# A change to a kernel

A Trainium2 kernel in raw Bass. Each change is traced through the code before it is run; then its result is given, and at the end why.

## The inputs

From the reference program:

~~~python
kernel_name = 'mk_adj_ffn_d1_adj_r2_925aa3'
_drawn_inputs = setup_inputs
def setup_inputs(seed: int=0):
    np.random.seed(seed)
    _w = jnp.asarray
    def _rec_inputs():
        import jax
        import jax.numpy as jnp
        _gk = jax.random.key(seed)
        x = -0.0003929 + 0.9999 * jax.random.normal(jax.random.fold_in(_gk, 1), (64, 128, 256), jnp.float32)
        _a = jax.random.bernoulli(jax.random.fold_in(_gk, 2), 0.0625, (128, 128))
        _a = jnp.logical_or(_a, jnp.swapaxes(_a, -1, -2))
        _a = jnp.logical_or(_a, jnp.eye(128, dtype=bool))
        _af = _a.astype(jnp.float32)
        _af = _af * jax.random.uniform(jax.random.fold_in(_gk, 3), (128, 128), jnp.float32, 0.05, 1)
        adj = _af
        return (x, adj)
    x, adj = _rec_inputs()
    def _L0_gnn_setup():
        import jax, jax.numpy as jnp
        import numpy as np
        B, N, F_IN, F_OUT = (16, 1024, 256, 256)
        key = jax.random.key(seed)
        k1, k2, k3 = jax.random.split(key, 3)
        x = jax.random.normal(k1, (B, N, F_IN), dtype=jnp.float32)
        adj = jax.random.uniform(k2, (N, N), dtype=jnp.float32)
        bound = np.sqrt(6.0 / F_OUT)
        weight = jax.random.uniform(k3, (F_IN, F_OUT), dtype=jnp.float32, minval=-bound, maxval=bound)
        bias = jnp.zeros((F_OUT,), dtype=jnp.float32)
        return {'x': x, 'adj': adj, 'weight': weight, 'bias': bias}
    _L0_gnn_all = _L0_gnn_setup()
    _L0_gnn_in = {k: v for k, v in _L0_gnn_all.items() if k in ('weight', 'bias')}
    del _L0_gnn_all
    def _L0_ffn_setup():
        import jax, jax.numpy as jnp
        import numpy as np
        D_MODEL = 256
        NUM_EXPERTS = 8
        TOP_K = 2
        FFN_MULT = 2
        HIDDEN = FFN_MULT * D_MODEL
        BATCH, SEQ = (4, 1024)
        key = jax.random.key(seed)
        k_x, k_g, k_bg, k_w1, k_w3, k_w2 = jax.random.split(key, 6)
        sd = 1.0 / np.sqrt(D_MODEL).astype(np.float32)
        sh = 1.0 / np.sqrt(HIDDEN).astype(np.float32)
        return {'x': jax.random.normal(k_x, (BATCH, SEQ, D_MODEL), dtype=jnp.float32), 'Wg': jax.random.normal(k_g, (D_MODEL, NUM_EXPERTS), dtype=jnp.float32) * sd, 'bg': jax.random.normal(k_bg, (NUM_EXPERTS,), dtype=jnp.float32) * 0.01, 'W1': jax.random.normal(k_w1, (NUM_EXPERTS, D_MODEL, HIDDEN), dtype=jnp.float32) * sd, 'W3': jax.random.normal(k_w3, (NUM_EXPERTS, D_MODEL, HIDDEN), dtype=jnp.float32) * sd, 'W2': jax.random.normal(k_w2, (NUM_EXPERTS, HIDDEN, D_MODEL), dtype=jnp.float32) * sh}
    _L0_ffn_all = _L0_ffn_setup()
    _L0_ffn_in = {k: v for k, v in _L0_ffn_all.items() if k in ('Wg', 'bg', 'W1', 'W3', 'W2')}
    del _L0_ffn_all
    return {'x': x, 'adj': adj, 'L0_gnn_weight': _L0_gnn_in['weight'], 'L0_gnn_bias': _L0_gnn_in['bias'], 'L0_ffn_Wg': _L0_ffn_in['Wg'], 'L0_ffn_bg': _L0_ffn_in['bg'], 'L0_ffn_W1': _L0_ffn_in['W1'], 'L0_ffn_W3': _L0_ffn_in['W3'], 'L0_ffn_W2': _L0_ffn_in['W2']}
def setup_inputs(seed=0):
    import zlib
    import numpy as np
    out = dict(_drawn_inputs(seed))
    spreads = {'L0_gnn_bias': (0.0, 0.1)}
    factors = {}
    for name, (base, spread) in spreads.items():
        noise = np.random.default_rng([zlib.crc32(name.encode()), seed]).standard_normal(out[name].shape)
        drawn = base * np.exp(spread * noise) if base else spread * noise
        out[name] = jnp.asarray(drawn.astype(out[name].dtype))
    for name, factor in factors.items():
        out[name] = (out[name] * factor).astype(out[name].dtype)
    return out
~~~

## The kernel

This version passes the check below. Parts that the changes do not touch are left out, as marked.

~~~python
from contextlib import ExitStack
import concourse.bass as bass
from concourse import mybir
ALU = mybir.AluOpType
ACT = mybir.ActivationFunctionType
F32 = mybir.dt.float32
F16 = mybir.dt.float16
BF16 = mybir.dt.bfloat16
I32 = mybir.dt.int32
U32 = mybir.dt.uint32
AX_X = mybir.AxisListType.X
P = 128
EPS = 1e-5
class Steps:
    def __init__(self, engine, semaphore):
        self.engine, self.semaphore, self.at, self.done = engine, semaphore, 0, 0
    def mark(self, instruction):
        instruction.then_inc(self.semaphore, 1)
        self.done += 1
    def wait(self):
        self.engine.wait_ge(self.semaphore, self.at + self.done)
    def link(self, instruction):
        self.mark(instruction)
        self.wait()
    def restart(self, at):
        self.at, self.done = at, 0
def build(nc, x, adj, gnn_w, gnn_b, wg, bg, w1, w3, w2, out):
    B, N, D = x.shape
    E, _, HID = w1.shape
    T = B * N
    TOP = 2
    assert N == P and D == 2 * P and HID == 4 * P and T % (4 * P) == 0
    KC = D // P
    HC = HID // P
    G = 4
    NG = T // (G * P)
    TILE = 2 * P
    NT = T * TOP // TILE + E - 1
    NTP = NT + 1
    REGION = T + TILE
    ROW = D + 8
    TOKEN, MARGIN, FIRST = D, D + 1, D + 2
    PIECE = KC * HID
    SLOT = 3 * PIECE
    PER_GROUP = G * P * TOP // TILE
    LEAD = 7
    ROUTED = LEAD - 1
    EARLY = ROUTED * PER_GROUP - (E - 1)
    PER_STEP = 2
    SQUARES, CUTS = 4, 4
    PAIR = 2
    FIRST_CUT = SQUARES
    assert HC * D == PIECE and PAIR * SQUARES == E and PAIR * CUTS == E and FIRST_CUT + CUTS == LEAD + 1
    INTERLEAVED = PER_STEP * (NG - 2 - LEAD)
    assert (NG - LEAD) % 2 == 1 and INTERLEAVED < EARLY and (NT - EARLY) % 2 == 0
    DVE_PIECES = 5
    LOW_MADE = {0: DVE_PIECES - 1, 1: DVE_PIECES, 3: DVE_PIECES + 1, 4: DVE_PIECES + 2, 5: DVE_PIECES + 3}
    X_SCALE = 2.0 ** 11
    DVE_LINKS = {"cut": 36, "tiles": 36}
    ROUTER = 4
    DOWN = (5, 7)
    TURN = 6
    SUM = 7
    tokens_in = x.rearrange("b n d -> (b n) d")
    routed = nc.dram_tensor("routed", (E * REGION + TILE, ROW), F32).ap()
    with ExitStack() as ctx:
        def sb(name, shape, dt):
            return ctx.enter_context(nc.sbuf_tensor(name, shape, dt))
        def sem(name):
            return ctx.enter_context(nc.semaphore(name))
        bank = [ctx.enter_context(nc.psum_tensor(f"bank{i}", [P, 512], F32)) for i in range(8)]
        ident32 = sb("ident32", [P, P], F32)
        ident16 = sb("ident16", [P, P], F16)
        before = sb("before", [P, P], BF16)
# ... lines 75 to 162 left out
        tanh = sb("tanh", [P, 2, 2], F32)
        gate = sb("gate", [P, 2, 2], F32)
        adj_loaded = sem("adj_loaded")
        bias_loaded = sem("bias_loaded")
# ... lines 167 to 226 left out
        w_low_pool = sem("w_low_pool")
        w_scaled_pool = sem("w_scaled_pool")
        counts_ready = sem("counts_ready")
        pad_at_ready = sem("pad_at_ready")
        tiles_ready = sem("tiles_ready")
        x_turned = sem("x_turned")
        xt_ready = sem("xt_ready")
        own_ready = sem("own_ready")
        gate_ready = sem("gate_ready")
        scale_step = sem("scale_step")
        table_step = sem("table_step")
        sum_taken = sem("sum_taken")
        margin_ready = sem("margin_ready")
        tanh_ready = sem("tanh_ready")
        up_ready = sem("up_ready")
        silu_ready = sem("silu_ready")
        hid_ready = sem("hid_ready")
        hid_high = sem("hid_high")
        hid_low = sem("hid_low")
        down_ready = sem("down_ready")
        y_ready = sem("y_ready")
        def phase1_steps(engine, step, between, steps=None):
            def pairs(n0, n1, kind):
                base = steps.at + steps.done if steps is not None else 0
                with engine.Fori(0, (n1 - n0) // 2) as i:
                    for k in range(2):
                        if steps is not None:
                            steps.restart(i * (2 * DVE_LINKS[kind]) + (base + k * DVE_LINKS[kind]))
                        step(i * 2 + (n0 + k), (n0 + k) % 2, kind)
                        assert steps is None or steps.done == DVE_LINKS[kind], (kind, steps.done)
                if steps is not None:
                    steps.restart(base + (n1 - n0) * DVE_LINKS[kind])
            for n in range(SQUARES):
                step(n, n % 2, "squares")
            step(SQUARES, SQUARES % 2, "scales")
            pairs(FIRST_CUT + 1, LEAD, "cut")
            step(LEAD, LEAD % 2, "cut")
            between()
            step(LEAD + 1, (LEAD + 1) % 2, "tiles")
            step(LEAD + 2, (LEAD + 2) % 2, "tiles")
            pairs(LEAD + 3, NG - 2, "tiles")
            step(NG - 2, (NG - 2) % 2, "tiles")
            step(NG - 1, (NG - 1) % 2, "last")
            step(NG, NG % 2, "end")
        def early(n, par, k):
            return (n - (LEAD + 1)) * PER_STEP + k, ((par - (LEAD + 1)) * PER_STEP + k) % 2
        def tiles_after(engine, tile, after={}):
            for i in range(INTERLEAVED, EARLY):
                tile(i, i % 2)
                if i in after:
                    after[i]()
            with engine.Fori(0, (NT - EARLY) // 2 - 1) as i:
                for k in range(2):
                    tile(i * 2 + (EARLY + k), (EARLY + k) % 2)
            tile(NT - 2, (NT - 2) % 2)
            tile(NT - 1, (NT - 1) % 2)
        def is_first(n, k=1):
            return isinstance(n, int) and n < k
        block = ctx.enter_context(nc.Block())
        @block.sync
        def _(sp):
            sp.dma_start(adj_sb[:, :], adj).then_inc(adj_loaded, 16)
            sp.dma_start(bias_row[:, 0, :], gnn_b.rearrange("(a d) -> a d", a=1)).then_inc(bias_loaded, 16)
            sp.dma_start(xg[:, 0, :, :], tokens_in[0:G * P, :].rearrange("(t p) d -> p t d", p=P)
                         ).then_inc(x_loaded[0], 16)
            sp.dma_start(gw_sb[:, :, :], gnn_w.rearrange("(c p) d -> p c d", p=P)).then_inc(gnn_loaded, 16)
            sp.dma_start(wg_sb[:, :, :], wg.rearrange("(c p) e -> p c e", p=P)).then_inc(router_loaded, 16)
            sp.dma_start(bg_sb[:, :], bg.partition_broadcast(P)).then_inc(router_loaded, 16)
            sp.dma_start(xg[:, 1, :, :], tokens_in[G * P:2 * G * P, :].rearrange("(t p) d -> p t d", p=P)
                         ).then_inc(x_loaded[1], 16)
            def load_weights(n):
                for e in range(n * PAIR, (n + 1) * PAIR):
                    for j, (w, c) in enumerate(((w1, KC), (w3, KC), (w2, HC))):
                        at = (e + 1) * SLOT + j * PIECE
                        sp.dma_start(weights[:, at:at + PIECE].rearrange("p (c h) -> p c h", c=c),
                                     w[e].rearrange("(c p) h -> p c h", p=P)).then_inc(w_loaded[n], 16)
            sp.wait_ge(bias_cut_ready, 1)
            for j in range(3):
                sp.dma_start(bias3[j:j + 1, :], bias_cut[:, j, :]).then_inc(bias_moved, 16)
            load_weights(0)
            def load_tile(i, par):
                if not is_first(i, 2):
                    sp.wait_ge(x_turned, i - 1)
                    sp.wait_ge(margin_ready, i - 1)
                at = sp.value_load(tile_row[0:1, bass.ds(i, 1)], min_val=0, max_val=E * REGION)
                sp.dma_start(xr[:, par, :, :],
                             routed[bass.ds(at, TILE), :].rearrange("(c p) w -> p c w", p=P)
                             ).then_inc(rows_loaded[par], 16)
            def step(n, par, kind):
                if kind != "end":
                    sp.wait_ge(h1_done, (n + 1) * G)
                    sp.dma_start(out[bass.ds(n * (G * P), G * P), :].rearrange("(t p) d -> p t d", p=P),
                                 h1[:, par, :, :]).then_inc(h1_stored[par], 16)
                    if not (isinstance(n, int) and n + 2 >= NG):
                        sp.dma_start(xg[:, par, :, :], tokens_in[bass.ds((n + 2) * (G * P), G * P), :].rearrange(
                            "(t p) d -> p t d", p=P)).then_inc(x_loaded[par], 16)
                if kind == "squares" and n + 1 < SQUARES:
                    load_weights(n + 1)
                if kind == "tiles":
# ... lines 326 to 328 left out
            def first_tiles():
                sp.wait_ge(tiles_ready, 1)
                for par in range(2):
                    sp.wait_ge(scattered[par], 16 * TOP * G * ((ROUTED + 1 - par) // 2))
                load_tile(0, 0)
                load_tile(1, 1)
# ... lines 335 to 346 left out
            sp.wait_ge(tiles_ready, 2)
            with sp.Fori(0, (NT - EARLY) // 2) as i:
                for k in range(2):
                    load_tile(i * 2 + (EARLY + k), (EARLY + k) % 2)
        @block.gpsimd
        def _(pool):
            steps = Steps(pool, pool_step)
            nc.gpsimd.memset(ident32[:, :], 0.0)
            nc.gpsimd.memset(ident16[:, :], 0.0)
# ... lines 356 to 375 left out
            nc.gpsimd.iota(pad_rows[:, :, TOKEN].bitcast(I32), pattern=[[P, 2]], base=T,
                           channel_multiplier=1).then_inc(consts_ready, 1)
            pool.wait_ge(consts_ready, 1)
            pool.dma_start(routed[E * REGION:E * REGION + TILE, :].rearrange("(c p) w -> p c w", p=P),
                           pad_rows[:, :, :]).then_inc(blank_stored, 16)
            pool.dma_start(out[T:T + TILE, :].rearrange("(c p) d -> p c d", p=P),
                           pad_rows[:, :, 0:D]).then_inc(dump_stored, 16)
            def low_parts(n, par):
                for t in range(G):
                    pool.wait_ge(high_ready, n * G + t + 1)
                    nc.gpsimd.tensor_tensor(rows16[:, par, t, D:2 * D], xn2[:, par, t, :], rows16[:, par, t, 0:D],
                                            ALU.subtract).then_inc(low_ready, 1)
            def scatter(n, par):
                pool.wait_ge(low_ready, (n + 1) * G)
                pool.wait_ge(places_ready, n + 1)
                pool.sem_inc(pool_passed)
                for t in range(G):
                    for k in range(TOP):
                        pool.indirect_dma_start(
                            routed, bass.IndirectOffsetOnAxis(ap=slot_index[:, par, k, t:t + 1], axis=0),
                            rows[:, par, t, :], None).then_inc(scattered[par], 16)
            def low_weights(n):
                e = (n - FIRST_CUT) * PAIR + 1
                piece = weights[:, bass.ds((e + 1) * SLOT + 2 * PIECE, PIECE)]
                pool.wait_ge(w_high, (n - FIRST_CUT + 1) * 3 * PAIR)
                pool.sem_inc(pool_passed)
                nc.gpsimd.tensor_tensor(piece, piece, w_scale[:, 0:1].to_broadcast([P, PIECE]), ALU.mult
                                        ).then_inc(w_scaled_pool, 1)
                pool.wait_ge(w_scaled_pool, n - FIRST_CUT + 1)
                pool.sem_inc(pool_passed)
                nc.gpsimd.tensor_tensor(halves[:, bass.ds(e * (2 * SLOT) + 5 * PIECE, PIECE)], piece,
                                        halves[:, bass.ds(e * (2 * SLOT) + 4 * PIECE, PIECE)], ALU.subtract
                                        ).then_inc(w_low_pool, 1)
            def add(i, par):
                pool.wait_ge(y_ready, i + 1)
                if not is_first(i):
                    pool.wait_ge(y_added, i * 32)
                pool.sem_inc(pool_passed)
                for c in range(2):
                    pool.indirect_dma_start(
                        out, bass.IndirectOffsetOnAxis(ap=target[:, par, c:c + 1], axis=0),
                        y[:, par, c, :], None, compute_op=ALU.add).then_inc(y_added, 16)
            def step(n, par, kind):
                if kind == "tiles":
                    low_parts(n - 1, 1 - par)
                    if is_first(n, LEAD + 2):
                        scatter(n - 2, par)
                    else:
                        i, tile_par = early(n, par, 0)
                        add(i - 1, 1 - tile_par)
                    scatter(n - 1, 1 - par)
                    add(*early(n, par, 0))
                    return
                if kind == "last":
                    low_parts(n - 1, 1 - par)
                    return
                if kind == "end":
                    low_parts(n - 1, 1 - par)
                    scatter(n - 2, par)
                    scatter(n - 1, 1 - par)
                    add(INTERLEAVED - 1, (INTERLEAVED - 1) % 2)
                    return
                if not is_first(n):
                    low_parts(n - 1, 1 - par)
# ... lines 440 to 443 left out
            def stored(groups):
                pool.wait_ge(dump_stored, 16)
                for par in range(2):
                    pool.wait_ge(h1_stored[par], 16 * groups // 2)
            phase1_steps(pool, step, lambda: stored(ROUTED))
            tiles_after(pool, add, {EARLY - 1: lambda: stored(NG)})
            pool.wait_ge(y_added, NT * 32)
        @block.scalar
        def _(act):
            act.wait_ge(degree_sum, 1)
            nc.scalar.activation(degree[:, 2:3], degree[:, 1:2], ACT.Sqrt).then_inc(degree_root, 1)
            def root(n, which, ready, done):
                act.wait_ge(ready, n + 1)
                nc.scalar.activation(std[:, which, :], mean_var[:, which, :, 1], ACT.Sqrt).then_inc(done, 1)
            def normalise1(n, par, tiles=range(G)):
                act.wait_ge(norm1_ready, n + 1)
                for t in tiles:
                    nc.scalar.activation(xn[:, par, t, :], xg[:, par, t, :], ACT.Identity,
                                         bias=shift[:, 0, t:t + 1], scale=inv_std[:, 0, t:t + 1]
                                         ).then_inc(xn_ready, 1)
            def turn_x(i, par):
                act.wait_ge(x_turned, i + 1)
                nc.scalar.copy(xt[:, par, :, :, :].rearrange("p a c s -> p (a c s)"),
                               bank[TURN][:, :].bitcast(F16)).then_inc(xt_ready, 1)
            def tile(i, par, turn_next=True, between=lambda hc: None):
                def high(hc):
                    act.wait_ge(hid_ready, i * HC + hc + 1)
                    nc.scalar.copy(hh[:, par, 0, hc, :], hid[:, hc, :]).then_inc(hid_high, 1)
                if not is_first(i, 2):
                    act.wait_ge(down_ready, i - 1)
                for hc in range(HC):
                    act.wait_ge(up_ready, i * HC + hc + 1)
                    if not (is_first(i) and hc < 2):
                        act.wait_ge(hid_ready, i * HC + hc - 1)
                    nc.scalar.activation(silu[:, hc % 2, :], bank[hc][:, 0:TILE], ACT.Silu,
                                         scale=silu_scale[:, 0:1]).then_inc(silu_ready, 1)
                    if hc >= 1:
                        high(hc - 1)
                    between(hc)
                high(HC - 1)
                if turn_next and not (isinstance(i, int) and i == NT - 1):
                    turn_x(i + 1, 1 - par)
                act.wait_ge(margin_ready, i + 1)
                nc.scalar.activation(tanh[:, par, :], margin[:, par, :], ACT.Tanh, scale=0.5).then_inc(tanh_ready, 1)
            def load_silu(times):
                if not is_first(times):
                    act.wait_ge(silu_loaded, times)
                nc.scalar.activation(silu_of_one[:, :], ones[:, 0:1], ACT.Silu).then_inc(silu_loaded, 1)
            def take_z(n, t):
                act.wait_ge(z_ready, n * G + t + 1)
                if not (is_first(n) and t < 2):
                    act.wait_ge(gnn_ready, n * G + t - 1)
                nc.scalar.copy(zt[:, t % 2, :], bank[t % 2][:, 0:D]).then_inc(zt_ready, 1)
            def take_rows(n, half):
                act.wait_ge(rows_turned, 2 * n + half + 1)
                if not is_first(n):
                    act.wait_ge(logits_ready, 2 * n)
                nc.scalar.copy(rows_t[:, half, :, :, :, :].rearrange("p t a c n -> p (t a c n)"),
                               bank[half][:, :].bitcast(F16)).then_inc(rows_taken[half], 1)
            def normalise2(n, par, tiles=range(G)):
                act.wait_ge(norm2_ready, n + 1)
                if not is_first(n, 2):
                    act.wait_ge(low_ready, (n - 1) * G)
                for t in tiles:
                    nc.scalar.activation(xn2[:, par, t, :], h1[:, par, t, :], ACT.Identity,
                                         bias=shift[:, 1, t:t + 1], scale=inv_std[:, 1, t:t + 1]
                                         ).then_inc(xn2_ready, 1)
            def high_parts(n, par, tiles=range(G)):
                if not is_first(n, 2):
                    act.wait_ge(scattered[par], (n - par) * (8 * TOP * G))
                for t in tiles:
                    act.wait_ge(xn2_ready, n * G + t + 1)
                    nc.scalar.copy(rows16[:, par, t, 0:D], xn2[:, par, t, :]).then_inc(high_ready, 1)
            def square_weights(n, pieces):
                if not pieces:
                    return
                act.wait_ge(w_loaded[n], 48 * PAIR)
                if n >= 1:
                    act.wait_ge(squares_summed, n)
                for k, j in pieces:
                    at = (n * PAIR + k + 1) * SLOT + j * PIECE
                    nc.scalar.activation(squares[:, k, j * PIECE:(j + 1) * PIECE], weights[:, at:at + PIECE],
                                         ACT.Square).then_inc(squares_act, 1)
            def cut_weights(n, pieces):
                for piece in pieces:
                    e, j = (n - FIRST_CUT) * PAIR + piece // 3, piece % 3
                    if piece != 2:
                        act.wait_ge(w_low, (n - FIRST_CUT) * DVE_PIECES + LOW_MADE[piece])
                    elif not is_first(n, FIRST_CUT + 1):
                        act.wait_ge(w_low_pool, n - FIRST_CUT)
                    nc.scalar.activation(halves[:, bass.ds(e * (2 * SLOT) + j * 2 * PIECE, PIECE)],
                                         weights[:, bass.ds((e + 1) * SLOT + j * PIECE, PIECE)],
                                         ACT.Identity, scale=w_scale[:, 0:1]).then_inc(w_high, 1)
# ... lines 537 to 539 left out
            def lead_step(n, par, kind):
                def cut(*pieces):
                    if kind in ("scales", "cut"):
                        cut_weights(n, pieces)
                def square(of, *pieces):
                    if kind == of and n >= 1:
                        square_weights(n - 1, pieces)
                take_z(n, 0)
# ... lines 548 to 579 left out
            def step(n, par, kind):
                if kind == "last":
                    take_z(n, 0)
                    take_z(n, 1)
# ... lines 584 to 598 left out
                elif kind == "tiles":
                    def fill(hc):
                        if hc == 0:
                            high_parts(n - 1, 1 - par, range(2))
                        elif hc < HC - 1:
                            if not is_first(n, LEAD + 2):
                                normalise2(n - 1, 1 - par, [hc + 1])
                            high_parts(n - 1, 1 - par, [hc + 1])
# ... lines 607 to 620 left out
                    tile(*early(n, par, 1), False, lambda hc: normalise1(n + 1, 1 - par, [hc]))
                else:
                    lead_step(n, par, kind)
            phase1_steps(act, step, lambda: None)
            tiles_after(act, tile)
        @block.vector
        def _(dve):
# ... lines 628 to 647 left out
            dve.wait_ge(adj_turned, 1)
            nc.vector.tensor_scalar(adj_t[:, :], bank[TURN][:, 0:P], degree[:, 1:2], None, ALU.mult
                                    ).then_inc(setup_ready, 1)
            def stats_of(which, ready):
                for t in range(G):
                    mark(nc.vector.bn_aggr(mean_var[:, which, t, :], stats[:, which, t, :]))
                steps.wait()
                nc.vector.tensor_scalar(mean_var[:, which, :, 1], mean_var[:, which, :, 1], EPS, None, ALU.add
                                        ).then_inc(ready, 1)
            def statistics1(n, par):
                dve.wait_ge(x_loaded[par], ((n - par) * 8) + 16)
                for t in range(G):
                    mark(nc.vector.bn_stats(stats[:, 0, t, :], xg[:, par, t, :]))
                steps.wait()
                dve.sem_inc(dve_passed)
                stats_of(0, stats1_ready)
            def inverse(n, which, std_ready, ready, scale):
                dve.wait_ge(std_ready, n + 1)
                link(nc.vector.reciprocal(inv_std[:, which, :], std[:, which, :]))
                if scale != 1.0:
                    link(nc.vector.tensor_scalar(inv_std[:, which, :], inv_std[:, which, :], scale, None, ALU.mult))
                nc.vector.scalar_tensor_tensor(shift[:, which, :], mean_var[:, which, :, 0], -1.0,
                                               inv_std[:, which, :], ALU.mult, ALU.mult).then_inc(ready, 1)
            def residual(n, par, tiles=range(G)):
                if not is_first(n, 2):
                    dve.wait_ge(h1_stored[par], (n - par) * 8)
                for t in tiles:
                    dve.wait_ge(gnn_ready, n * G + t + 1)
                    nc.vector.tensor_tensor(h1[:, par, t, :], bank[2 + t % 2][:, 0:D], xg[:, par, t, :], ALU.add
                                            ).then_inc(h1_done, 1)
                    if t >= 1:
                        dve.wait_ge(h1_done, n * G + t)
                        mark(nc.vector.bn_stats(stats[:, 1, t - 1, :], h1[:, par, t - 1, :]))
                if G - 1 not in tiles:
                    return
                dve.wait_ge(h1_done, n * G + G)
                mark(nc.vector.bn_stats(stats[:, 1, G - 1, :], h1[:, par, G - 1, :]))
# ... lines 685 to 687 left out
            def take_rows(n):
                dve.wait_ge(rows_turned, 2 * n + 2)
                if not is_first(n):
                    dve.wait_ge(logits_ready, 2 * n)
                nc.vector.tensor_copy(rows_t[:, 1, :, :, :, :].rearrange("p t a c n -> p (t a c n)"),
                                      bank[1][:, :].bitcast(F16)).then_inc(rows_taken[1], 1)
            def route(n, par):
                dve.wait_ge(logits_ready, 2 * (n + 1))
                nc.vector.scalar_tensor_tensor(
                    logits[:, :, :], bank[ROUTER][:, 0:G * E].rearrange("p (t e) -> p t e", t=G), logit_scale[:, 0:1],
                    bg_sb[:, :].unsqueeze(1).to_broadcast([P, G, E]), ALU.mult, ALU.add).then_inc(logits_taken, 1)
                dve.wait_ge(logits_taken, n + 1)
# ... lines 700 to 728 left out
            def places(n, par):
                dve.wait_ge(before_ready, n + 1)
                link(nc.vector.tensor_tensor(place[:, :, :],
                                             bank[ROUTER][:, 0:G * E].rearrange("p (t e) -> p t e", t=G),
                                             region_of[:, :].unsqueeze(1).to_broadcast([P, G, E]), ALU.add))
                for k in range(TOP):
                    mark(nc.vector.tensor_tensor(place_of[:, k, :, :], onehot[:, k, :, :], place[:, :, :], ALU.mult))
                steps.wait()
                link(nc.vector.tensor_reduce(slot_of[:, :, :], place_of[:, :, :, :], AX_X, ALU.add))
                nc.vector.tensor_copy(slot_index[:, par, :, :], slot_of[:, :, :]).then_inc(places_ready, 1)
            def wg_largest():
                dve.wait_ge(wg_summed, 1)
                nc.vector.tensor_reduce(wg_norm[:, 0:1], bank[ROUTER][:, 0:KC * E], AX_X, ALU.max
                                        ).then_inc(wg_max_taken, 1)
                dve.wait_ge(wg_max_taken, 1)
                nc.vector.tensor_scalar(wg_norm[:, 1:2], wg_norm[:, 0:1], 1.05, 2.0 ** -60, ALU.mult, ALU.max
                                        ).then_inc(wg_norm_ready, 1)
            def powers(one, root, low, inverse_of_low):
                one.link(nc.vector.tensor_scalar(low.bitcast(I32), root.bitcast(I32), 0x7F800000, None,
                                                 ALU.bitwise_and))
                one.link(nc.vector.tensor_scalar(inverse_of_low.bitcast(I32), low.bitcast(I32), 0x7F800000, None,
                                                 ALU.bitwise_xor))
# ... lines 751 to 772 left out
            def low_weights(n, pieces):
                for piece in pieces:
                    e, j = (n - FIRST_CUT) * PAIR + piece // 3, piece % 3
                    dve.wait_ge(w_high, e * 3 + (j + 1))
                    nc.vector.scalar_tensor_tensor(
                        halves[:, bass.ds(e * (2 * SLOT) + (2 * j + 1) * PIECE, PIECE)],
                        weights[:, bass.ds((e + 1) * SLOT + j * PIECE, PIECE)], w_scale[:, 0:1],
                        halves[:, bass.ds(e * (2 * SLOT) + 2 * j * PIECE, PIECE)], ALU.mult, ALU.subtract
                    ).then_inc(w_low, 1)
            table = Steps(dve, table_step)
            def shared_out(c0, c1, number):
                n = c1 - c0
                table.link(nc.vector.tensor_tensor(upto[:, :, :], up_to[:, :, :],
                                                   number[:, :].unsqueeze(1).to_broadcast([P, E, E]), ALU.mult))
                table.link(nc.vector.tensor_reduce(ends[:, :], upto[:, :, :], AX_X, ALU.add))
                table.link(nc.vector.tensor_tensor(
                    past[:, 0:n, :], tile_no[:, 0:n].unsqueeze(2).to_broadcast([P, n, E]),
                    ends[:, :].unsqueeze(1).to_broadcast([P, n, E]), ALU.is_ge))
# ... lines 791 to 806 left out
            def counted(times, dst, rounding):
                dve.wait_ge(counts_ready, times)
                table.link(nc.vector.tensor_copy(count[:, :], bank[ROUTER if times == 2 else SUM][:, 0:E]))
                if times == 2:
                    table.link(nc.vector.tensor_tensor(expert_tmp[:, 0, :], count[:, :], region_of[:, :], ALU.add))
                    nc.vector.tensor_copy(pad_at[:, :], expert_tmp[:, 0, :]).then_inc(pad_at_ready, 1)
                table.link(nc.vector.tensor_scalar(count_i[:, 0, :], count[:, :], float(rounding), None, ALU.add))
                table.link(nc.vector.tensor_scalar(count_i[:, 1, :], count_i[:, 0, :], TILE.bit_length() - 1, None,
                                                   ALU.logical_shift_right))
                table.link(nc.vector.tensor_copy(dst[:, :], count_i[:, 1, :]))
            def early_table():
                counted(1, full, 0)
                shared_out(0, EARLY, full)
                located(0, EARLY, full, 0.0)
                table.mark(nc.vector.memset(first[:, E:E + 1], 0.0))
                table.link(nc.vector.tensor_tensor(expert_tmp[:, 0, :], full[:, :], ends[:, :], ALU.subtract))
                table.link(nc.vector.tensor_scalar(expert_tmp[:, 1, :], expert_tmp[:, 0, :], float(EARLY), 0.0,
                                                   ALU.add, ALU.max))
                table.link(nc.vector.tensor_tensor(first[:, 0:E], expert_tmp[:, 1, :], full[:, :], ALU.min))
            def late_table():
                counted(2, whole, TILE - 1)
                table.mark(nc.vector.tensor_tensor(left[:, :], whole[:, :], first[:, 0:E], ALU.subtract))
                table.link(nc.vector.tensor_tensor(coef[:, :], whole[:, :], first[:, 1:E + 1], ALU.subtract))
                shared_out(EARLY, NT, left)
            def read_meta(i, par):
                dve.wait_ge(rows_loaded[par], (i - par) * 8 + 16)
                if not is_first(i, 2):
                    dve.wait_ge(y_added, (i - 1) * 32)
                nc.vector.tensor_copy(target[:, par, :], xr[:, par, :, TOKEN].bitcast(I32))
                nc.vector.tensor_scalar(own[:, par, :], xr[:, par, :, FIRST], tile_expert[:, bass.ds(i, 1)], 2.0,
                                        ALU.is_equal, ALU.mult).then_inc(own_ready, 1)
                dve.wait_ge(own_ready, i + 1)
                nc.vector.scalar_tensor_tensor(margin[:, par, :], own[:, par, :], 1.0, xr[:, par, :, MARGIN],
                                               ALU.subtract, ALU.mult).then_inc(margin_ready, 1)
            def tile(i, par, midway=lambda: None, before_y=lambda: None):
                def low(hc):
                    dve.wait_ge(hid_high, i * HC + hc + 1)
                    nc.vector.tensor_tensor(hh[:, par, 1, hc, :], hid[:, hc, :], hh[:, par, 0, hc, :],
                                            ALU.subtract).then_inc(hid_low, 1)
                for hc in range(HC):
                    if hc == 2:
                        midway()
                    if hc == HC - 1:
                        read_meta(i, par)
                    dve.wait_ge(silu_ready, i * HC + hc + 1)
                    if not is_first(i):
                        dve.wait_ge(hid_low, (i - 1) * HC + hc + 1)
                    nc.vector.scalar_tensor_tensor(hid[:, hc, :], bank[hc][:, TILE:2 * TILE], up_scale[:, 0:1],
                                                   silu[:, hc % 2, :], ALU.mult, ALU.mult).then_inc(hid_ready, 1)
                    if hc >= 1:
                        low(hc - 1)
                low(HC - 1)
                before_y()
                if not is_first(i):
                    scale_y(i - 1, 1 - par)
                dve.wait_ge(tanh_ready, i + 1)
                nc.vector.tensor_scalar(gate[:, par, :], tanh[:, par, :], 1.0, y_scale[:, 0:1], ALU.add, ALU.mult
                                        ).then_inc(gate_ready, 1)
            def scale_y(i, par):
                dve.wait_ge(gate_ready, i + 1)
                dve.wait_ge(down_ready, i + 1)
                for c in range(2):
                    last = nc.vector.tensor_scalar(y[:, par, c, :], bank[DOWN[par]][:, c * D:(c + 1) * D],
                                                   gate[:, par, c:c + 1], None, ALU.mult)
                last.then_inc(y_ready, 1)
            dve.wait_ge(consts_ready, 1)
            statistics1(0, 0)
            inverse(0, 0, std1_ready, norm1_ready, 1.0)
            def lead_step(n, par, kind):
                def low(*pieces):
                    if kind in ("scales", "cut"):
                        low_weights(n, pieces)
                def square(k):
                    if kind not in ("squares", "scales") or n == 0:
                        return
                    dve.wait_ge(w_loaded[n - 1], 48 * PAIR)
                    if n >= 2:
                        dve.wait_ge(squares_summed, n - 1)
                    end = ((n - 1) * PAIR + k + 2) * SLOT
                    piece = weights[:, end - PIECE:end]
                    nc.vector.tensor_tensor(squares[:, k, SLOT - PIECE:SLOT], piece, piece, ALU.mult
                                            ).then_inc(squares_dve, 1)
                statistics1(n + 1, 1 - par)
                if not is_first(n, 2):
                    route(n - 2, par)
                inverse(n + 1, 0, std1_ready, norm1_ready, 1.0)
# ... lines 893 to 904 left out
                if kind == "scales":
                    dve.wait_ge(squares_summed, SQUARES)
                    nc.vector.tensor_reduce(norm[:, 0:1], bank[SUM][:, :], AX_X, ALU.max).then_inc(sum_taken, 1)
                    dve.wait_ge(sum_taken, 1)
                    nc.vector.tensor_scalar(norm[:, 1:2], norm[:, 0:1], 1.05, 2.0 ** -60, ALU.mult, ALU.max
                                            ).then_inc(norm_ready, 1)
                else:
                    square(1)
                if is_first(n):
                    cut_router()
                else:
                    take_rows(n - 1)
                if kind == "scales":
# ... lines 918 to 920 left out
            def step(n, par, kind):
                if kind == "last":
                    inverse(n - 1, 1, std2_ready, norm2_ready, X_SCALE)
                    residual(n, par)
# ... lines 925 to 931 left out
                elif kind == "tiles":
# ... lines 933 to 942 left out
                    tile(*early(n, par, 1), midway=lambda: places(n - 1, 1 - par))
                else:
                    lead_step(n, par, kind)
            def table_and_route():
                early_table()
                route(LEAD - 1, (LEAD - 1) % 2)
            def last_places():
                places(NG - 1, (NG - 1) % 2)
            def tile_or_first(i, par):
                tile(i, par, midway=last_places if is_first(i, INTERLEAVED + 1) else lambda: None)
            phase1_steps(dve, step, table_and_route, steps)
            tiles_after(dve, tile_or_first, {
                INTERLEAVED: late_table,
                INTERLEAVED + 1: lambda: located(EARLY, NT, coef, first[:, 0:1])})
            scale_y(NT - 1, (NT - 1) % 2)
        @block.tensor
        def _(pe):
            pe.wait_ge(consts_ready, 1)
            pe.wait_ge(adj_half, 1)
            nc.tensor.transpose(bank[TURN][:, 0:P], adj_sb[:, :], ident32[:, :]).then_inc(adj_turned, 1)
            pe.wait_ge(wg_squared, 1)
            nc.tensor.matmul(bank[ROUTER][:, 0:KC * E], ones[:, :], wg_squares[:, :, :].rearrange("p c e -> p (c e)"),
                             start=True, stop=True).then_inc(wg_summed, 1)
            pe.wait_ge(setup_ready, 1)
            def z(n, par, t):
                pe.wait_ge(xn_ready, n * G + t + 1)
                for c in range(KC):
                    mm = nc.tensor.matmul(bank[t % 2][:, c * P:(c + 1) * P], xn[:, par, t, c * P:(c + 1) * P],
                                          adj_t[:, :], start=True, stop=True)
                mm.then_inc(z_ready, 1)
            def gnn(n, t):
                pe.wait_ge(zt_ready, n * G + t + 1)
                if not (is_first(n) and t < 2):
                    pe.wait_ge(h1_done, n * G + t - 1)
                if is_first(n) and t == 0:
                    pe.wait_ge(gnn_loaded, 16)
                    pe.wait_ge(bias_moved, 48)
                o = bank[2 + t % 2][:, 0:D]
                nc.tensor.matmul(o, ones[0:3, :], bias3[:, :], start=True, stop=False)
                for c in range(KC):
                    mm = nc.tensor.matmul(o, zt[:, t % 2, c * P:(c + 1) * P], gw_sb[:, c, :],
                                          start=False, stop=(c == KC - 1))
                mm.then_inc(gnn_ready, 1)
            def turn_rows(n, par, half):
                pe.wait_ge(low_ready, n * G + 2 * half + 2)
                o = bank[half][:, :].bitcast(F16)
                for t in range(2):
                    for part in range(2):
                        for c in range(KC):
                            at = ((t * 2 + part) * KC + c) * P
                            mm = nc.tensor.transpose(o[:, at:at + P], rows16[:, par, 2 * half + t,
                                                                             part * D + c * P:part * D + (c + 1) * P],
                                                     ident16[:, :])
                mm.then_inc(rows_turned, 1)
            def router(n, half):
                pe.wait_ge(rows_taken[half], n + 1)
                if half == 0:
                    if is_first(n):
                        pe.wait_ge(wg_ready, 1)
                    else:
                        pe.wait_ge(places_ready, n)
                for t in range(2):
                    at = (2 * half + t) * E
                    terms = [(c, a, b) for c in range(KC) for a, b in ((0, 0), (0, 1), (1, 0))]
                    for j, (c, a, b) in enumerate(terms):
                        mm = nc.tensor.matmul(bank[ROUTER][:, at:at + E], rows_t[:, half, t, a, c, :], wg16[:, b, c, :],
                                              start=(j == 0), stop=(j == len(terms) - 1))
                mm.then_inc(logits_ready, 1)
            def picks_before(n, par):
                pe.wait_ge(picks_ready, n + 1)
                o = bank[ROUTER]
                nc.tensor.matmul(o[:, 0:G * E], before[:, :], picks[:, :, :].rearrange("p t e -> p (t e)"),
                                 start=True, stop=False)
                for t in range(G - 1):
                    nc.tensor.matmul(o[:, (t + 1) * E:G * E], ones[:, :],
                                     picks[:, t, :].unsqueeze(1).to_broadcast([P, G - 1 - t, E]),
                                     start=False, stop=False)
                nc.tensor.matmul(o[:, 0:G * E], ones[:, :], running[:, par, :].unsqueeze(1).to_broadcast([P, G, E]),
                                 start=False, stop=True).then_inc(before_ready, 1)
            def sum_squares(n):
                for k in range(PAIR):
                    pe.wait_ge(squares_act, (n * PAIR + k + 1) * 2)
                    pe.wait_ge(squares_dve, n * PAIR + k + 1)
                    for j in range(SLOT // 512):
                        mm = nc.tensor.matmul(bank[SUM][:, :], ones[:, :], squares[:, k, j * 512:(j + 1) * 512],
                                              start=(n == 0 and k == 0 and j == 0),
                                              stop=(n == SQUARES - 1 and k == PAIR - 1 and j == SLOT // 512 - 1))
                mm.then_inc(squares_summed, 1)
            def counts(groups, in_bank):
                pe.wait_ge(running_ready, groups)
                pe.wait_ge(places_ready, groups)
                nc.tensor.matmul(bank[in_bank][:, 0:E], ones[:, :], running[:, groups % 2, :], start=True, stop=True
                                 ).then_inc(counts_ready, 1)
            def turn_x(i, par):
                pe.wait_ge(rows_loaded[par], (i - par) * 8 + 16)
                if not is_first(i):
                    pe.wait_ge(xt_ready, i)
                o = bank[TURN][:, :].bitcast(F16)
                for c in range(2):
                    for part in range(2):
                        for k in range(KC):
                            at = (part * KC + k) * TILE + c * P
                            mm = nc.tensor.transpose(o[:, at:at + P],
                                                     xr16[:, par, c, part * D + k * P:part * D + (k + 1) * P],
                                                     ident16[:, :])
                mm.then_inc(x_turned, 1)
            def weights_of(i):
                return pe.value_load(tile_weights[0:1, bass.ds(i, 1)], min_val=0, max_val=(E - 1) * 2 * SLOT)
            def down(i, par):
                w = weights_of(i)
                pe.wait_ge(hid_low, (i + 1) * HC)
                if not is_first(i, 2):
                    pe.wait_ge(y_ready, i - 1)
                for c in range(2):
                    terms = [(hc, a, b) for hc in range(HC) for a, b in ((0, 0), (0, 1), (1, 0))]
                    for j, (hc, a, b) in enumerate(terms):
                        mm = nc.tensor.matmul(bank[DOWN[par]][:, c * D:(c + 1) * D],
                                              hh[:, par, a, hc, c * P:(c + 1) * P],
                                              halves[:, bass.ds(w + ((4 + b) * PIECE + hc * D), D)],
                                              start=(j == 0), stop=(j == len(terms) - 1))
                mm.then_inc(down_ready, 1)
            def tile(i, par, w=None, turn_next=True, h1_taken=None, midway=lambda: None):
                if w is None:
                    w = weights_of(i)
                pe.wait_ge(xt_ready, i + 1)
                for hc in range(HC):
                    if not is_first(i):
                        pe.wait_ge(hid_ready, (i - 1) * HC + hc + 1)
                    if hc == 2:
                        midway()
                    if hc == 2 and h1_taken is not None:
                        pe.wait_ge(h1_done, h1_taken)
                    for side in range(2):
                        terms = [(k, a, b) for k in range(KC) for a, b in ((0, 0), (0, 1), (1, 0))]
                        for j, (k, a, b) in enumerate(terms):
                            mm = nc.tensor.matmul(
                                bank[hc][:, side * TILE:(side + 1) * TILE],
                                halves[:, bass.ds(w + ((2 * side + a) * PIECE + k * HID + hc * P), P)],
                                xt[:, par, b, k, :], start=(j == 0), stop=(j == len(terms) - 1))
                    mm.then_inc(up_ready, 1)
                if turn_next and not (isinstance(i, int) and i == NT - 1):
                    turn_x(i + 1, 1 - par)
                if not is_first(i):
                    down(i - 1, 1 - par)
            def finish(n, par, before_router=lambda: None):
                turn_rows(n, par, 0)
                turn_rows(n, par, 1)
                before_router()
                router(n, 0)
                router(n, 1)
            def banks_free(i):
                pe.wait_ge(hid_ready, (i + 1) * HC)
            def gnn_products(n, par, before_gnn=lambda t: None):
                z(n, par, 0)
                for t in range(G):
                    if t + 1 < G:
                        z(n, par, t + 1)
                    before_gnn(t)
                    gnn(n, t)
            def step(n, par, kind):
                if kind == "end":
                    finish(n - 1, 1 - par, lambda: turn_x(INTERLEAVED, INTERLEAVED % 2))
                elif kind == "last":
                    gnn_products(n, par, lambda t: banks_free(INTERLEAVED - 1) if t == 0 else None)
                    finish(n - 1, 1 - par)
                    picks_before(n - 1, 1 - par)
                elif kind == "tiles":
                    a, a_par = early(n, par, 0)
                    b, b_par = early(n, par, 1)
                    w = None if is_first(n, LEAD + 2) else weights_of(a)
                    def before_gnn(t):
                        if t == 0 and not is_first(n, LEAD + 2):
                            turn_x(a, a_par)
                            banks_free(a - 1)
                        if t == 2 and is_first(n, LEAD + 2):
                            picks_before(n - 2, par)
                    gnn_products(n, par, before_gnn)
# ... lines 1120 to 1129 left out
                    pe.wait_ge(hid_ready, b * HC + 2)
                else:
                    def before_gnn(t):
                        if t == 0 and kind in ("squares", "scales") and n >= 2:
                            sum_squares(n - 2)
                        if t == 2 and not is_first(n, 2):
                            picks_before(n - 2, par)
                    gnn_products(n, par, before_gnn)
# ... lines 1138 to 1141 left out
            def last_picks():
                picks_before(NG - 1, (NG - 1) % 2)
            def tile_or_first(i, par):
                tile(i, par, midway=last_picks if is_first(i, INTERLEAVED + 1) else lambda: None)
            phase1_steps(pe, step, lambda: counts(ROUTED, SUM))
            tiles_after(pe, tile_or_first, {
                INTERLEAVED: lambda: counts(NG, ROUTER),
                EARLY - 1: lambda: pe.wait_ge(tiles_ready, 2)})
            down(NT - 1, (NT - 1) % 2)
_INS = ["x", "adj", "L0_gnn_weight", "L0_gnn_bias", "L0_ffn_Wg", "L0_ffn_bg", "L0_ffn_W1", "L0_ffn_W3", "L0_ffn_W2"]
PAD_ROWS = 2 * P
def kernel(**inputs):
# ... lines 1154 to 1159 left out
    for name in _INS:
        a = _np.ascontiguousarray(inputs[name])
        arrays[f"in_{name}_dram"] = a
        args.append(nc.dram_tensor(f"in_{name}_dram", a.shape, _mybir.dt.from_np(a.dtype), kind="ExternalInput").ap())
    b, n, d = inputs["x"].shape
    out = nc.dram_tensor("out_0_dram", (b * n + PAD_ROWS, d), F32, kind="ExternalOutput").ap()
    build(nc, *args, out)
    r = _run(nc, [arrays], core_ids=[0])
    return r.results[0]["out_0_dram"][:b * n].reshape(b, n, d)
~~~

## The check

Each version is built for the chip and then run in the instruction-level simulator with its race detector on. The run must end, and the outputs must be finite and agree with the reference within bounds. A version can fail by a data race, a semaphore race, a deadlock, NaN or inf, wrong values, a read of memory that it has not written, or a refusal by the build. The simulator fills memory that was never written with NaN and refuses most reads of bytes that still belong to an earlier tile.

## Change 1, to the kernel above

~~~diff
--- before.py
+++ after.py
@@ -245,6 +245,8 @@
         hid_low = sem("hid_low")
         down_ready = sem("down_ready")
         y_ready = sem("y_ready")
+        half_down = sem("half_down")
+        half_y = sem("half_y")
         def phase1_steps(engine, step, between, steps=None):
             def pairs(n0, n1, kind):
                 base = steps.at + steps.done if steps is not None else 0
@@ -282,6 +284,10 @@
             tile(NT - 1, (NT - 1) % 2)
         def is_first(n, k=1):
             return isinstance(n, int) and n < k
+        def is_last(i):
+            return isinstance(i, int) and i == NT - 1
+        def y_bank(i, par, c):
+            return bank[TURN if is_last(i) and c == 0 else DOWN[par]][:, c * D:(c + 1) * D]
         block = ctx.enter_context(nc.Block())
         @block.sync
         def _(sp):
@@ -407,11 +413,16 @@
                                         halves[:, bass.ds(e * (2 * SLOT) + 4 * PIECE, PIECE)], ALU.subtract
                                         ).then_inc(w_low_pool, 1)
             def add(i, par):
-                pool.wait_ge(y_ready, i + 1)
+                if is_last(i):
+                    pool.wait_ge(half_y, 1)
+                else:
+                    pool.wait_ge(y_ready, i + 1)
                 if not is_first(i):
                     pool.wait_ge(y_added, i * 32)
                 pool.sem_inc(pool_passed)
                 for c in range(2):
+                    if is_last(i) and c == 1:
+                        pool.wait_ge(y_ready, i + 1)
                     pool.indirect_dma_start(
                         out, bass.IndirectOffsetOnAxis(ap=target[:, par, c:c + 1], axis=0),
                         y[:, par, c, :], None, compute_op=ALU.add).then_inc(y_added, 16)
@@ -481,7 +492,7 @@
                         high(hc - 1)
                     between(hc)
                 high(HC - 1)
-                if turn_next and not (isinstance(i, int) and i == NT - 1):
+                if turn_next and not is_last(i):
                     turn_x(i + 1, 1 - par)
                 act.wait_ge(margin_ready, i + 1)
                 nc.scalar.activation(tanh[:, par, :], margin[:, par, :], ACT.Tanh, scale=0.5).then_inc(tanh_ready, 1)
@@ -864,11 +875,18 @@
                                         ).then_inc(gate_ready, 1)
             def scale_y(i, par):
                 dve.wait_ge(gate_ready, i + 1)
-                dve.wait_ge(down_ready, i + 1)
+                if is_last(i):
+                    dve.wait_ge(half_down, 1)
+                else:
+                    dve.wait_ge(down_ready, i + 1)
                 for c in range(2):
-                    last = nc.vector.tensor_scalar(y[:, par, c, :], bank[DOWN[par]][:, c * D:(c + 1) * D],
-                                                   gate[:, par, c:c + 1], None, ALU.mult)
-                last.then_inc(y_ready, 1)
+                    if is_last(i) and c == 1:
+                        dve.wait_ge(down_ready, i + 1)
+                    scaled = nc.vector.tensor_scalar(y[:, par, c, :], y_bank(i, par, c), gate[:, par, c:c + 1], None,
+                                                     ALU.mult)
+                    if is_last(i) and c == 0:
+                        scaled.then_inc(half_y, 1)
+                scaled.then_inc(y_ready, 1)
             dve.wait_ge(consts_ready, 1)
             statistics1(0, 0)
             inverse(0, 0, std1_ready, norm1_ready, 1.0)
@@ -1056,10 +1074,12 @@
                 for c in range(2):
                     terms = [(hc, a, b) for hc in range(HC) for a, b in ((0, 0), (0, 1), (1, 0))]
                     for j, (hc, a, b) in enumerate(terms):
-                        mm = nc.tensor.matmul(bank[DOWN[par]][:, c * D:(c + 1) * D],
+                        mm = nc.tensor.matmul(y_bank(i, par, c),
                                               hh[:, par, a, hc, c * P:(c + 1) * P],
                                               halves[:, bass.ds(w + ((4 + b) * PIECE + hc * D), D)],
                                               start=(j == 0), stop=(j == len(terms) - 1))
+                    if is_last(i) and c == 0:
+                        mm.then_inc(half_down, 1)
                 mm.then_inc(down_ready, 1)
             def tile(i, par, w=None, turn_next=True, h1_taken=None, midway=lambda: None):
                 if w is None:
@@ -1080,7 +1100,7 @@
                                 halves[:, bass.ds(w + ((2 * side + a) * PIECE + k * HID + hc * P), P)],
                                 xt[:, par, b, k, :], start=(j == 0), stop=(j == len(terms) - 1))
                     mm.then_inc(up_ready, 1)
-                if turn_next and not (isinstance(i, int) and i == NT - 1):
+                if turn_next and not is_last(i):
                     turn_x(i + 1, 1 - par)
                 if not is_first(i):
                     down(i - 1, 1 - par)
~~~

### Trace

1. The diff, hunk by hunk.
- Hunk 1: two new semaphores, `half_down` and `half_y`.
- Hunk 2: helpers `is_last(i)` and `y_bank(i, par, c)`. The second picks `bank[TURN]` (bank 6) for the last tile and c = 0, otherwise `bank[DOWN[par]]`. Columns stay `c * D:(c + 1) * D`.
- Hunk 3: Pool `add`. For the last tile it waits on `half_y` 1 up front and on `y_ready` i + 1 before c = 1.
- Hunk 4: ScalarE `tile`. The last-tile test is now `is_last(i)`.
- Hunk 5: VectorE `scale_y`. For the last tile it waits on `half_down` 1, then on `down_ready` before c = 1, reads `y_bank`, and increments `half_y` on c = 0.
- Hunk 6: TensorE `down` writes `y_bank` and increments `half_down` on the last matmul of c = 0 of the last tile.
- Hunk 7: TensorE `tile`, same substitution as hunk 4.

2. Constants. T = 64·128 = 8192, E = 8, TILE = 256, NT = 16384/256 + 7 = 71, so the last tile is 70 with par 0. NG = 16, PER_GROUP = 4, EARLY = 24 − 7 = 17, INTERLEAVED = 14. `(NT - EARLY) % 2` = 54 % 2 = 0, which agrees with the assert. The loop in `tiles_after` runs 26 trips over tiles 17 to 68, then `tile(69, 1)` and `tile(70, 0)` with Python ints. DOWN[0] = 5 and DOWN[1] = 7.

3. Hunks 4 and 7. `is_last(i)` is the replaced expression word for word, so the emitted program is unchanged there.

4. Which calls see `is_last` true? On TensorE, `down(i - 1, ...)` gets 68 from `tile(69)` and 69 from `tile(70)`; only the closing `down(NT - 1, ...)` passes 70. On VectorE the closing `scale_y(NT - 1, ...)` alone does. On Pool, `add(70, 0)` comes from `tiles_after`. Inside the `Fori` loops that run tiles, i is not an int and the test is false. For tiles 0, 30 and 69, `y_bank` returns the old slice and the waits are the old ones. Each new semaphore gets one increment and one wait for 1, so no wait can be met by a different increment.

5. Does the new write into bank 6 overtake the last read of it? `down(70, 0)` with c = 0 writes `bank[6][:, 0:256]`. The last earlier writer is TensorE `turn_x(70, 0)`, issued in `tile(69)`. Its reader is ScalarE `turn_x(70, 0)`: `nc.scalar.copy(xt[...], bank[TURN][:, :].bitcast(F16)).then_inc(xt_ready, 1)`, the 71st such increment since tiles count from 0. TensorE `tile(70)` begins with `pe.wait_ge(xt_ready, i + 1)` = 71, and `down(70)` is issued after it. The increment sits on the copy itself, so the read has completed. No `turn_x(71)` exists on either engine. The write-after-read is closed by that wait.

6. Accumulation in bank 6. The group of 12 terms starts with `start=(j == 0)`. The Trainium skill, "PSUM — Partial Sum Buffer", states that such a matmul clears the written-bits of the whole bank on the quadrants written and overwrites its own elements. The output has 128 partitions, so leftover transpose data in columns 0:256 is overwritten and then accumulated on. The c = 1 group writes `bank[5][:, 256:512]`, also opening with start. One open group per bank; 256 fp32 columns fit inside the 512 of a bank.

7. Is bank 5 free for c = 1? Its previous reader is `scale_y(68, 0)`, whose last instruction raises `y_ready` to 69. `down(70)` keeps `pe.wait_ge(y_ready, i - 1)` = 69 before both halves. Unchanged.

8. Does VectorE read a finished half, and can it collide with TensorE? `scale_y(70)` waits `half_down` ≥ 1, attached to the last matmul (j = 11) of c = 0. The Trainium skill, "TensorE: Matmul & The Clock Gate", states that matmuls start and end in program order, so all 12 have finished. VectorE then reads bank 6, columns 0:256, while TensorE writes bank 5: different banks, and no engine touches bank 6 later. For c = 1, `dve.wait_ge(down_ready, i + 1)` = 71 precedes the read of `bank[5][:, 256:512]`; `down` has then run for tiles 0 to 70, 71 increments. Both slices read were written by `down(70)` through the same `y_bank`.

9. Increments per instruction. In `down(70)`, `half_down` goes on the last matmul of c = 0 and `down_ready` on the last of c = 1, two distinct instructions. In `scale_y(70)`, `scaled` for c = 0 carries `half_y`, and after the loop `scaled` names the c = 1 instruction, which carries `y_ready`. No instruction carries two. The operands are as before: a VectorE `tensor_scalar` with one PSUM fp32 input and an SBUF pointer scalar.

10. Writes to `y[:, 0, c, :]` against the DMA of tile 68 that read it. `read_meta(70, 0)` waits `y_added` ≥ (70 − 1)·32 = 2208, the adds of tiles 0 to 68, and it lies earlier on the VectorE stream than `scale_y(70)`. `add(69)` is itself issued only after `y_added` ≥ 69·32 = 2208, so its increments cannot fill that count. The wait on `gate_ready` 71 remains ahead of both halves.

11. Pool `add(70, 0)`. It waits `half_y` ≥ 1, then `y_added` ≥ 2240, then issues the DMA for c = 0, reading `y[:, 0, 0, :]` and `target[:, 0, 0:1]`. The y half is complete by `half_y`. Is `target` still ordered now that the first wait is not `y_ready`? `read_meta(70)` writes `target` with a `tensor_copy` that carries no increment; the next VectorE instruction increments `own_ready`, and VectorE waits on 71 of it. The c = 0 scale comes after that wait and after `gate_ready` 71, so `half_y` follows the same chain of later VectorE completions that `y_ready` did, short by one instruction. The c = 1 DMA is issued after `pool.wait_ge(y_ready, i + 1)` = 71. VectorE's write of `y[:, 0, 1, :]` may overlap the c = 0 DMA, which reads the disjoint bytes `y[:, 0, 0, :]`.

12. The two accumulating DMAs into `out`. They are not ordered with each other, before or after the change. Their destinations come from `target[:, 0, 0]` and `target[:, 0, 1]`. For a real tile these are different tokens of one expert, and `pad_rows` gets `iota` with `base=T`, `pattern=[[P, 2]]` and channel multiplier 1, giving 256 distinct rows. How tile 70's rows are chosen lies in `located`, which is left out. Ordering against tile 69's adds holds through the wait for 2240. The closing wait for 71·32 = 2272 counts the same increments.

13. Deadlock? `down(70)` needs `hid_low` 284 and `y_ready` 69, both produced in VectorE code ahead of `scale_y(70)`. `half_down` then releases VectorE, `half_y` releases Pool, and nothing upstream waits on `add(70)`. The chain has no cycle.

14. Resources. Two more semaphores and no new memory. The semaphore declarations span lines 165 to 247, at most about 85 lines, plus two, against the 256 on the core, of which some are reserved. Some are per-parity lists in lines left out, so the exact total cannot be formed.

15. Weighing. No race, ambiguous wait, cycle or unwritten read was found. The riskiest new access is the matmul into `bank[TURN]`, closed by `pe.wait_ge(xt_ready, i + 1)` in `tile(70)`; next is the early read of bank 6, closed by `dve.wait_ge(half_down, 1)`. The remaining risk is a build limit on semaphores. The version is expected to pass.

Verdict before the run: it passes the check (chance of passing: 93 in 100).

### Result

The version passed the check.

## Why change 1 passed

A near version failed with a data race:

~~~text
PsumBankConflict: PSUM bank conflict (core 0): DVE READ(bank5) and the earlier PE WRITE(bank5) both use PSUM bank 5, partitions 0-31, and nothing orders them: the earlier instruction is PE instruction #6772 and engine DVE is only synchronized with PE instructions through #6760.
Prior Instruction I-12291 :  PE Matmult out=[dt.float32@bank5_set+256:[[512, 128], [1, 256]]] in=[dt.float16@weights_set:R[PE_tmp_12269][[55296, 128], [1, 256]], dt.float16@shared_set+3968:[[6144, 128], [1, 128]]] start_tensor_calc=False stop_tensor_calc=True tile_size=(128, 128) tile_position=(0, 0)  update:S[down_ready]++1
[cut]
~~~

From that version to this one:

~~~diff
--- before.py
+++ after.py
@@ -287,4 +287,6 @@
         def is_last(i):
             return isinstance(i, int) and i == NT - 1
+        def y_bank(i, par, c):
+            return bank[TURN if is_last(i) and c == 0 else DOWN[par]][:, c * D:(c + 1) * D]
         block = ctx.enter_context(nc.Block())
         @block.sync
@@ -881,6 +883,6 @@
                     if is_last(i) and c == 1:
                         dve.wait_ge(down_ready, i + 1)
-                    scaled = nc.vector.tensor_scalar(y[:, par, c, :], bank[DOWN[par]][:, c * D:(c + 1) * D],
-                                                     gate[:, par, c:c + 1], None, ALU.mult)
+                    scaled = nc.vector.tensor_scalar(y[:, par, c, :], y_bank(i, par, c), gate[:, par, c:c + 1], None,
+                                                     ALU.mult)
                     if is_last(i) and c == 0:
                         scaled.then_inc(half_y, 1)
@@ -1073,5 +1075,5 @@
                     terms = [(hc, a, b) for hc in range(HC) for a, b in ((0, 0), (0, 1), (1, 0))]
                     for j, (hc, a, b) in enumerate(terms):
-                        mm = nc.tensor.matmul(bank[DOWN[par]][:, c * D:(c + 1) * D],
+                        mm = nc.tensor.matmul(y_bank(i, par, c),
                                               hh[:, par, a, hc, c * P:(c + 1) * P],
                                               halves[:, bass.ds(w + ((4 + b) * PIECE + hc * D), D)],
~~~

The change lets VectorE scale the first half of tile 70 after `gate_ready` and `half_down`, without waiting for `down_ready`, so TensorE may still be running the 12 matmuls of c = 1. The Trainium skill, "PSUM — Partial Sum Buffer", states the deciding rule: two engines on one bank and quadrant at once collide, even on disjoint columns. The message applies the same rule.

In the near version both halves lived in `bank[DOWN[par]]`, bank 5 for par 0. The message names a write at `bank5_set+256` carrying `update:S[down_ready]++1`, the last matmul of c = 1. It is #6772, while DVE is synchronized only through #6760. The gap of 12 matches the 12 terms, so #6760 is likely the matmul carrying `half_down`, and the read likely the c = 0 `tensor_scalar`, whose text is cut.

`y_bank` sends that half to `bank[TURN]`, bank 6, in `down` and in `scale_y` alike, so the early read and the running matmuls use different banks. Before the change, `dve.wait_ge(down_ready, i + 1)` preceded both reads of bank 5; it still guards c = 1.

Bank 6 is free because TensorE's `tile(70)` waits `xt_ready` ≥ 71, raised by ScalarE's last copy out of it, before `down(70)` is issued. The pass is a simulator result; the chip was not run.

The trace in hindsight. The forecast was right. Step 8 decided it: after `half_down` VectorE reads bank 6 while TensorE writes bank 5, with the same missing order that failed the near version, where both used bank 5. Step 5 closed the reuse of bank 6 with `xt_ready` 71. Step 12 rested on the left-out `located`, and step 14 on left-out semaphore declarations; the build accepted the two added semaphores, which settles that doubt. Step 11 ordered the `target` copy by later VectorE completions without a direct increment; the simulator raised no race there, and the chip was not run.

To carry over. When a change lets VectorE read part of a matmul result before the rest is finished, check that the part read and the part still being written lie in different PSUM banks or quadrants, since disjoint columns do not suffice. Then find the wait that orders the borrowed bank's last reader before the new write.
